# A change to a kernel

A Trainium2 kernel in raw Bass. Each change is traced through the code before it is run; then its result is given, and at the end why.

## The inputs

From the reference program:

~~~python
kernel_name = 'mk_flamingo_gated_d1_seqx_r4_4389c5'
~~~

The reference program's inputs, by name, type and shape:

~~~text
x: float32 [8, 256, 256]
ctx_1024: float32 [8, 256, 256]
mask_BxS2_bf1: bool [8, 256]
mask_BxSxS2_bf1: bool [8, 256, 256]
g_xattn: float32 [1]
g_ffn: float32 [1]
L0_xattn_Wq: float32 [256, 256]
L0_xattn_Wk: float32 [256, 256]
L0_xattn_Wv: float32 [256, 256]
L0_xattn_Wo: float32 [256, 256]
L0_xattn_bo: float32 [256]
L0_ffn_clip_x: float32 [1]
L0_ffn_clip_down: float32 [1]
L0_ffn_w_gate: float32 [704, 256]
L0_ffn_w_up: float32 [704, 256]
L0_ffn_w_down: float32 [256, 704]
~~~

## The kernel

This version passes the check below. Parts that the changes do not touch are left out, as marked.

~~~python
from contextlib import ExitStack
import concourse.bass as bass
from concourse import mybir
P = 128
ALU = mybir.AluOpType
ACT = mybir.ActivationFunctionType
AX = mybir.AxisListType
F32 = mybir.dt.float32
BF16 = mybir.dt.bfloat16
U8 = mybir.dt.uint8
MAGIC = 12582912.0
QMAX = 127.0
MASKED = 1e30
EPS = 1e-5
class Chain:
    def __init__(self, engine, sem):
        self.engine, self.sem, self.base, self.n = engine, sem, 0, 0
    def then(self, instruction):
        instruction.then_inc(self.sem, 1)
        self.n += 1
        return self.base + self.n
    def wait(self):
        self.engine.wait_ge(self.sem, self.base + self.n)
    def step(self, instruction):
        self.then(instruction)
        self.wait()
    def loop(self, i, per_iteration):
        self.before = self.base + self.n
        self.per = per_iteration
        self.base, self.n = self.before + i * per_iteration, 0
    def end(self, iterations):
        assert self.n == self.per, (self.n, self.per)
        self.base, self.n = self.before + iterations * self.per, 0
def flamingo_block(nc, x, ctx_in, mask_rows, mask_full, g_xattn, g_ffn, Wq, Wk, Wv, Wo, bo,
                   clip_x, clip_down, w_gate, w_up, w_down, out):
    B, S, E = x.shape
    I = w_gate.shape[0]
    H = 16
    D = E // H
    EC = E // P
    QC = S // P
    NT = B * QC
    T = B * S
    IC = -(-I // P)
    ILAST = I - (IC - 1) * P
    GROUPS = H // 4
    TERM_GROUPS = ((0, 3, 0), (3, 2, 1), (5, 1, 2))
    HI, MID, LO = (0, 2), (1, 1), (2, 0)
    KR = 6 * D
    KM = KR + 2
    HH = H // 2
    NCH = 4
    CW = T // NCH
    CT = CW // P
    PE_AT = {("pv", 3): H + 1, "max_tr": 1, ("back", 3): H + 3, ("pv", 0): 5, "att_tr": H + 5, "out": H + 7,
             ("pv", 1): 9, "next_max_tr": 9, ("back", 0): 11, ("pv", 2): 13, ("back", 1): 13, ("back", 2): H}
    DVE_AT = {("rec", 0): 12, ("div", 0): 13, ("rec", 1): 14, ("div", 1): 14, ("rec", 2): H, ("div", 2): H + 1,
              ("div", 3): H + 5, ("rec", 3): H + 4, "residual": H + 8, ("stats", 0): H + 10, ("stats", 1): H + 11,
              "means": H + 12}
    ACT_AT = {("ot", 3): H + 1, "max": 1, ("ot", 0): 7, "att": H + 5, ("ot", 1): 11, "next_max": 9, ("ot", 2): 13}
    POOL_CHUNKS, DVE_CHUNKS = (1, 4), (0, 2, 3, 5)
    SCALE = float(D) ** -0.5
    assert E == 2 * P and S == 2 * P and D == 16 and CW == 512
    scratch = nc.dram_tensor("qk_parts", (B, 2, 3, E, S), BF16).ap()
# ... lines 65 to 67 left out
    with ExitStack() as stack:
        def sb(name, shape, dt=F32):
            return stack.enter_context(nc.sbuf_tensor(name, shape, dt))
        def pb(name, shape, dt=F32):
            return stack.enter_context(nc.psum_tensor(name, shape, dt))
        def sem(name):
            return stack.enter_context(nc.semaphore(name))
# ... lines 75 to 107 left out
        mask_all = sb("mask_all", [P, 1])
        full_rows = sb("full_rows", [P, 1], mybir.dt.int32)
        pad_u8 = sb("pad_u8", [NT, P], U8)
        pad_f = sb("pad_f", [NT, P])
# ... lines 112 to 122 left out
        q_st = big[:, 0:words].bitcast(BF16).rearrange("p (a h s) -> p a h s", a=2, h=H)
        k_st = big[:, words:2 * words].bitcast(BF16).rearrange("p (a h s) -> p a h s", a=2, h=H)
        ctx_rows = big[:, 2 * words:2 * words + 2 * QC * E].rearrange("p (a c e) -> p a c e", a=2, c=QC)
        p_buf = big[:, 2 * words:2 * words + HH * QC * S].rearrange("p (h c s) -> p h c s", h=HH, c=QC)
# ... lines 127 to 129 left out
        def part(size, first=False):
            used[0] = size if first else used[0] + size
            assert used[0] <= 8192
            return arena[:, used[0] - size:used[0]]
# ... lines 134 to 162 left out
        stored = sem("stored")
        idents, consts, ones_rows = sem("idents"), sem("consts"), sem("ones_rows")
        w_tr, w_ready = sem("w_tr"), sem("w_ready")
        tanhs, tg_ready = sem("tanhs"), sem("tg_ready")
        mask_ready, pad_ready = sem("mask_ready"), sem("pad_ready")
        gate_ready, carrier = sem("gate_ready"), sem("carrier")
        all_ready, full_counted, full_ready = sem("all_ready"), sem("full_counted"), sem("full_ready")
        stats_done, rstd_done, xn_ready = sem("stats_done"), sem("rstd_done"), sem("xn_ready")
        xt_done, ct_done = sem("xt_done"), sem("ct_done")
        xn_t_ready, ctx_t_ready = sem("xn_t_ready"), sem("ctx_t_ready")
        q_done, k_done, v_done = sem("q_done"), sem("k_done"), sem("v_done")
        hi_done, mid_done, lo_done = sem("hi_done"), sem("mid_done"), sem("lo_done")
        res_done = sem("res_done")
        v_stored = sem("v_stored")
        w_scaled, w_rounded, w_whole = sem("w_scaled"), sem("w_rounded"), sem("w_whole")
        wq_tr, wq_ready = sem("wq_tr"), sem("wq_ready")
        diag_ready, diag_done, wd_scale_ready = sem("diag_ready"), sem("diag_done"), sem("wd_scale_ready")
        a_done, max_done = sem("a_done"), sem("max_done")
        mt_done, mf_done, mp_done = sem("mt_done"), sem("mf_done"), sem("mp_done")
        s_done, exp_done = sem("s_done"), sem("exp_done")
        v_ready = sem("v_ready")
        pv_done, ot_done = sem("pv_done"), sem("ot_done")
        ot_tr, nrm_done = sem("ot_tr"), sem("nrm_done")
        at_tr, at_done = sem("at_tr"), sem("at_done")
        wo_done, x_res_ready, x2_done = sem("wo_done"), sem("x_res_ready"), sem("x2_done")
        means_done, hat_done = sem("means_done"), sem("hat_done")
        row_done = sem("row_done")
        rs2_ready, amax_part, amax_spread, scale_ready = (
            sem("rs2_ready"), sem("amax_part"), sem("amax_spread"), sem("scale_ready"))
        poison_sum, x_over_scale, last_hat = sem("poison_sum"), sem("x_over_scale"), sem("last_hat")
        xq_ready, xq_tr, xq_t_ready = sem("xq_ready"), sem("xq_tr"), sem("xq_t_ready")
        pool_h_done, up_copied, pool_x = sem("pool_h_done"), sem("up_copied"), sem("pool_x")
        gate_done, up_done, silu_done, h_done = sem("gate_done"), sem("up_done"), sem("silu_done"), sem("h_done")
        pad_zero, h_scale_ready = sem("pad_zero"), sem("h_scale_ready")
        y_rounded, y_free, hq_ready = sem("y_rounded"), sem("y_free"), sem("hq_ready")
        down_done, y_scaled, x2_stored = sem("down_done"), sem("y_scaled"), sem("x2_stored")
        out_last, summed = sem("out_last"), sem("summed")
        dve_chain, pool_chain = sem("dve_chain"), sem("pool_chain")
        G, CLIP, TG, EXPC, SIG = (scal[:, n:n + 2] for n in (0, 2, 4, 6, 8))
        AMAX, S_X, INV_X, HMAX, S_H, INV_H, OUT_S, PSUM_, PALL, TMP, TMP2 = (scal[:, n:n + 1] for n in range(10, 21))
        block = stack.enter_context(nc.Block())
        def tiles(b):
            return slice(QC * b, QC * b + QC) if isinstance(b, int) else bass.ds(b * QC, QC)
        def tile(t):
            return slice(t, t + 1) if isinstance(t, int) else bass.ds(t, 1)
        def at_head(places, h, b, p, first=False, ahead=True):
            return [(what, b - 1, 1 - p) if at >= H else (what, b, p) for what, at in places.items()
                    if at == h + H and not first or at == h and (ahead or "next" not in what)]
        def leftover(places):
            return [what for what, at in sorted(places.items(), key=lambda x: x[1]) if at >= H]
        def w_load(queue, n, w):
            queue.dma_start(w_rows[:, n], w.rearrange("(c p) e -> p c e", p=P)).then_inc(w_in[n], 16)
        def ctx_load(queue, b):
            if b >= 2:
                queue.wait_ge(ct_done, b - 1)
            queue.dma_start(ctx_rows[:, b % 2], ctx_dram[:, tiles(b)]).then_inc(c_in[b % 2], 16)
        def product_free(n, c):
            if c in POOL_CHUNKS:
                return pool_h_done, 2 * n + (c // 3 + 1)
            return h_done, 4 * n + (DVE_CHUNKS.index(c) + 1)
        def hats(n):
            return v_all[:, n * CT:(n + 1) * CT].rearrange("p t e -> p (t e)")
        def alone(engine):
            engine.sem_inc(carrier, 1)
        def pairs(engine, first, last, step):
            with engine.Fori(0, (last - first + 1) // 2) as i:
                step(i * 2 + first, first % 2, i)
                step(i * 2 + (first + 1), 1 - first % 2, i)
        @block.sync
        def _(sp):
            def x_load(b):
                if b >= 2:
                    sp.wait_ge(x_in[b % 2], 16 * (b // 2))
                sp.dma_start(x_rows[:, tiles(b)], x_dram[:, tiles(b)]).then_inc(x_in[b % 2], 16)
            for p in range(2):
                sp.sem_inc(parts_out[p], 16)
            x_load(0)
            w_load(sp, 0, Wq)
            x_load(1)
            ctx_load(sp, 1)
            x_load(2)
            x_load(3)
            ctx_load(sp, 2)
            x_load(4)
            ctx_load(sp, 3)
            for n, v in enumerate((g_xattn, g_ffn, clip_x, clip_down)):
                sp.dma_start(scal[:, n:n + 1], v.partition_broadcast(P)).then_inc(small_in, 16)
            sp.dma_start(tg_bo[:], bo.partition_broadcast(P)).then_inc(small_in, 16)
            sp.dma_start(pad_u8[:], mask_rows.rearrange("b (c p) -> (b c) p", p=P)).then_inc(pad_in, 16)
            for g, w in enumerate((w_gate, w_up)):
                sp.dma_start(wgu_rows[:, g, 0:IC - 1],
                              w[0:(IC - 1) * P].rearrange("(c p) e -> p c e", p=P)).then_inc(ffn_w_in, 16)
                sp.dma_start(wgu_rows[0:ILAST, g, IC - 1], w[(IC - 1) * P:I]).then_inc(ffn_w_in, 16)
            sp.dma_start(wd_rows[:], w_down.rearrange("(c p) i -> p c i", p=P)).then_inc(ffn_w_in, 16)
            for b in range(5, B):
                x_load(b)
            w_load(sp, 3, Wo)
            def stack_load(b, p, half):
                h = slice(HH * half, HH * half + HH)
                parts_of = [scratch[tile(b), w].rearrange("a k (d h) s -> (a k d) h s", h=H) for w in range(2)]
                done = stack_in[p][half]
                for at, n, k in TERM_GROUPS:
                    sp.dma_start(q_st[at * D:(at + n) * D, p, h], parts_of[0][0:n * D, h]).then_inc(done, 16)
                    sp.dma_start(k_st[at * D:(at + n) * D, p, h], parts_of[1][k * D:(k + n) * D, h]
                                 ).then_inc(done, 16)
            def max_rows(b, p, half):
                sp.wait_ge(mp_done, 2 * b + half + 1)
                for k in range(2):
                    sp.dma_start(q_st[KR + k:KR + k + 1, p, HH * half:HH * half + HH],
                                 max_parts[:, half, k]).then_inc(max_in[half], 16)
            for b in range(B):
                if b == 7:
                    max_rows(0, 0, 0)
                sp.wait_ge(mid_done, 2 * b + 2)
                sp.wait_ge(lo_done, 2 * b + 2)
                sp.dma_start(scratch[b].rearrange("w k (c p) s -> p (w k c) s", p=P),
                             parts[:, b % 2].rearrange("p w k (c s) -> p (w k c) s", c=EC)
                             ).then_inc(parts_out[b % 2], 16)
                if b + 4 < B:
                    ctx_load(sp, b + 4)
                if 2 <= b <= 5:
                    first, half = divmod(b - 2, 2)
                    sp.wait_ge(parts_out[first], 32)
                    stack_load(first, first, half)
            for p in range(2):
                sp.wait_ge(parts_out[p], 16 + 16 * B // 2)
            def step(b, p, i=None, ahead=True, after=True):
                max_rows(b, p, 1)
                if after:
                    sp.wait_ge(s_done, H * b + HH)
                    stack_load(b + 2, p, 0)
                if ahead:
                    max_rows(b + 1, 1 - p, 0)
                if after:
                    sp.wait_ge(s_done, H * b + H)
                    stack_load(b + 2, p, 1)
            step(0, 0)
            step(1, 1)
            pairs(sp, 2, 5, step)
            step(6, 0, after=False)
            step(7, 1, ahead=False, after=False)
            sp.wait_ge(scale_ready, 1)
            for b in range(B - 1):
                sp.wait_ge(x2_done, b + 1)
                sp.dma_start(out_dram[:, tiles(b)], x_rows[:, tiles(b)]).then_inc(x2_stored, 16)
            sp.wait_ge(out_last, 1)
            sp.dma_start(out_dram[:, tiles(B - 1)], x_rows[:, tiles(B - 1)]).then_inc(stored, 16)
            sp.wait_ge(stored, 16)
            sp.wait_ge(summed, 16 * (B - 1))
        @block.gpsimd
        def _(pool):
            chain = Chain(pool, pool_chain)
            pool.memset(ident_f[:], 0.0).then_inc(idents, 1)
            pool.memset(ident_b[:], 0.0).then_inc(idents, 1)
            pool.wait_ge(idents, 2)
            for m in (ident_f, ident_b):
                pool.affine_select(out=m[:], in_=m[:], compare_op=ALU.not_equal, fill=1.0, base=0,
                                   pattern=[[-1, P]], channel_multiplier=1).then_inc(idents, 1)
            chain.step(pool.memset(minus_half[:], -0.5))
            pool.sem_inc(rs2_ready, 1)
            pool.memset(wd_t[ILAST:P, IC - 1], 0.0).then_inc(pad_zero, 1)
            pool.wait_ge(pad_zero, 1)
            def rstd(y, var, v, t, out):
                alone(pool)
                chain.step(pool.tensor_scalar(v, var, EPS, None, ALU.add))
                chain.step(pool.tensor_tensor(y, v, minus_half[:], ALU.pow))
                chain.step(pool.tensor_tensor(t, v, y, ALU.mult))
                chain.step(pool.tensor_tensor(v, t, y, ALU.mult))
                alone(pool)
                chain.step(pool.tensor_scalar(t, v, -0.5, 1.5, ALU.mult, ALU.add))
                alone(pool)
                return pool.tensor_tensor(out, y, t, ALU.mult)
            def project_rstd(b, p, i=None):
                pool.wait_ge(stats_done, b + 1)
                rstd(rs1[:, p], mv1[:, p, :, 1], newton[:, 0], newton[:, 1], rs1[:, p]).then_inc(rstd_done, 1)
            def lo_parts(b, p):
                for w in range(2):
                    pool.wait_ge(mid_done, 2 * b + w + 1)
                    pool.tensor_tensor(parts[:, p, w, LO[w]], resid[:, p, w], parts[:, p, w, MID[w]],
                                       ALU.subtract).then_inc(lo_done, 1)
            def project(b, p, i=None):
                project_rstd(b + 3, 1 - p)
                lo_parts(b, p)
            for b in range(3):
                project_rstd(b, b % 2)
            pool.wait_ge(rstd_done, 3)
            pool.memset(k_st[KR:KM].rearrange("r a h s -> r (a h s)").bitcast(mybir.dt.uint32), 0x3F803F80
                        ).then_inc(ones_rows, 1)
            pool.wait_ge(ones_rows, 1)
            with pool.Fori(0, 2) as i:
                chain.loop(i, 10)
                project(i * 2, 0)
                project(i * 2 + 1, 1)
            chain.end(2)
            def v_copy(b, p):
                alone(pool)
                pool.tensor_copy(v_cur[:, p, :, :, 0:D],
                                 v_all[:, tiles(b)].rearrange("p c (h d) -> p c h d", h=H)).then_inc(v_ready, 1)
            def max_split(b, half):
                pool.wait_ge(mf_done, 2 * b + half + 1)
                alone(pool)
                chain.step(pool.tensor_copy(max_parts[:, half, 0], max_f[:, half]))
                pool.tensor_tensor(max_parts[:, half, 1], max_f[:, half], max_parts[:, half, 0],
                                   ALU.subtract).then_inc(mp_done, 1)
            def second_rstd(b):
                pool.wait_ge(means_done, b + 1)
                alone(pool)
                rstd(newton[:, 2], mv2_now[:, :, 1], newton[:, 0], newton[:, 1], rs2[:, tiles(b)]).then_inc(rs2_ready, 1)
            def hat(b):
                pool.wait_ge(v_ready, b + 1)
                pool.wait_ge(rs2_ready, b + 2)
                for c in range(QC):
                    t = tile(b * QC + c)
                    done = pool.tensor_scalar(v_all[:, t].squeeze(1), x_rows[:, t].squeeze(1), mv2_now[:, c, 0:1],
                                              rs2[:, t], ALU.subtract, ALU.mult)
                done.then_inc(hat_done, 1)
            def step(b, p, i=None, first=False, early=False, ahead=True):
                if not first:
                    pool.wait_ge(max_in[1], 32 * b)
                max_split(b, 1)
                pool.tensor_tensor(x_rows[:, tiles(b)], x_rows[:, tiles(b)],
                                   tg_bo[:].unsqueeze(1).to_broadcast([P, QC, E]), ALU.add
                                   ).then_inc(x_res_ready, 1)
                if ahead:
                    if not first:
                        pool.wait_ge(pv_done, GROUPS * b)
                    v_copy(b + 1, 1 - p)
                if not early:
                    hat(b - 2)
                if ahead:
                    pool.wait_ge(max_in[0], 32 * (b + 1))
                    max_split(b + 1, 0)
                if not first:
                    second_rstd(b - 1)
            project(4, 0)
            lo_parts(5, 1)
            pool.wait_ge(v_stored, 2)
            pool.wait_ge(consts, 1)
            v_copy(0, 0)
            lo_parts(6, 0)
            max_split(0, 0)
            lo_parts(7, 1)
            pool.wait_ge(tg_ready, 1)
            pool.wait_ge(v_stored, B + 1)
            step(0, 0, first=True, early=True)
            step(1, 1, early=True)
            for b in range(2, B - 1):
                step(b, b % 2)
            step(7, 1, ahead=False)
            hat(B - 2)
            second_rstd(B - 1)
            pool.wait_ge(rs2_ready, B + 1)
            pool.wait_ge(pv_done, GROUPS * B)
            pool.memset(h_all[ILAST:P, IC - 1], 0.0).then_inc(pad_zero, 1)
            pool.wait_ge(pad_zero, 2)
            def over_scale(n):
                pool.tensor_scalar(xq[:, n % 2].rearrange("p t e -> p (t e)"), hats(n), INV_X, MAGIC, ALU.mult, ALU.add
                                   ).then_inc(pool_x, 1)
            pool.wait_ge(scale_ready, 1)
            pool.wait_ge(last_hat, 1)
            pool.wait_ge(xq_ready, 1)
            over_scale(2)
            for n in range(NCH):
                for m, c in enumerate(POOL_CHUNKS):
                    pool.wait_ge(silu_done, n * IC + c + 4)
                    pool.wait_ge(up_copied, 2 * n + m + 1)
                    pool.tensor_tensor(h_all[:, c, n * CW:(n + 1) * CW], up_scaled[:], silu[:, 1], ALU.mult
                                       ).then_inc(pool_h_done, 1)
                    if n == 0 and m == 0:
                        pool.wait_ge(xq_ready, 2)
                        over_scale(3)
            pool.wait_ge(x2_stored, 16 * (B - 1))
            for b in range(B - 1):
                pool.wait_ge(y_scaled, b + 5)
                pool.dma_start(out_dram[:, tiles(b)], v_all[:, tiles(b)], accum_op=ALU.add).then_inc(summed, 16)
        @block.scalar
        def _(act):
            ctx_load(act, 0)
            w_load(act, 1, Wk)
            w_load(act, 2, Wv)
            act.dma_start(mask_u8[:], mask_full.rearrange("b (c p) s -> p (b c) s", p=P)).then_inc(mask_in, 16)
            act.sem_inc(silu_done, 3)
            def weight_copy(n):
                act.wait_ge(w_tr, n + 1)
                src = spare[n % 2][:].rearrange("p (c f) -> p c f", c=EC)
                if n < 2:
                    for c in range(EC):
                        done = act.activation(w_t[:, n, c].rearrange("p (d h) -> p d h", d=D),
                                              src[:, c].rearrange("p (h d) -> p d h", d=D), ACT.Copy)
                else:
                    done = act.activation(w_t[:, n], src, ACT.Copy)
                done.then_inc(w_ready, 1)
            def xt_copy(b, p):
                act.wait_ge(xt_done, b + 1)
                act.activation(xn_t[:, p], bank_b[:, p], ACT.Copy).then_inc(xn_t_ready, 1)
            def project(b, p, j, ahead=True, pieces=(0, 0, 0), middle=None):
                for w, done in enumerate((q_done, k_done)):
                    act.wait_ge(done, b + 1)
                    if w == 0:
                        act.wait_ge(parts_out[p], 16 * j + 16)
                    act.activation(parts[:, p, w, HI[w]], bank_a[:, w], ACT.Copy).then_inc(hi_done, 1)
                    if w == 0:
                        if middle:
                            middle()
                        round_weights(pieces[0], pieces[1])
                for w in range(2):
                    act.wait_ge(res_done, 2 * b + w + 3)
                    act.activation(parts[:, p, w, MID[w]], resid[:, p, w], ACT.Copy).then_inc(mid_done, 1)
                    if w == 0:
                        act.wait_ge(v_done, b + 1)
                        act.activation(v_all[:, tiles(b)], bank_o[:].rearrange("p (c e) -> p c e", c=QC), ACT.Copy
                                       ).then_inc(v_stored, 1)
                if ahead:
                    xt_copy(b + 2, p)
                round_weights(pieces[1], pieces[2])
            for n in range(2):
                weight_copy(n)
            xt_copy(0, 0)
            weight_copy(2)
            xt_copy(1, 1)
            act.wait_ge(consts, 3)
            def max_copy(b, half, start=False):
                act.wait_ge(mt_done, 2 * b + half + 1)
                if not start:
                    act.wait_ge(mp_done, 2 * b + half - 1)
                act.activation(max_f[:, half], bank_m[0:HH, 0:S], ACT.Copy).then_inc(mf_done, 1)
            weight_pieces = [(wgu_rows[0:r, g, c], g * IC + c, r) for g in range(2) for c in range(IC)
                             for r in [P if c < IC - 1 else ILAST]]
            weight_pieces += [(wd_rows[:, c], 2 * IC + c, P) for c in range(EC)]
            def round_weights(first, last):
                if last > first:
                    act.wait_ge(w_scaled, 1)
                for rows, n, r in weight_pieces[first:last]:
                    act.activation(rows, rows, ACT.Identity, scale=w_inv[0:r, n:n + 1], bias=magic[0:r]
                                   ).then_inc(w_rounded, 1)
            def mask_biases(b):
                act.wait_ge(mask_in, 16)
                t = bass.ds(b * (2 * QC), 2 * QC)
                act.activation(mask_bias[:, t], mask_u8[:, t], ACT.Identity, scale=MASKED, bias=minus_masked[:]
                               ).then_inc(mask_ready, 1)
            def project_and_mask(b, p, j):
                project(b, p, j)
                mask_biases(b)
            pairs(act, 0, 3, project_and_mask)
            act.wait_ge(small_in, 80)
            act.activation(TG, G, ACT.Tanh).then_inc(tanhs, 1)
            act.activation(EXPC, CLIP, ACT.Exp, scale=-1.0).then_inc(tanhs, 1)
            weight_copy(3)
            project(4, 0, 2)
            act.wait_ge(ffn_w_in, 80)
            project(5, 1, 2, pieces=(0, 1, 2))
            project(6, 0, 3, ahead=False, pieces=(2, 3, 5))
            project(7, 1, 3, ahead=False, pieces=(5, 6, 8), middle=lambda: max_copy(0, 0, True))
            def exp(b, h, start):
                act.wait_ge(s_done, H * b + h + 1)
                if not (start and h < HH):
                    act.wait_ge(pv_done, GROUPS * b + h // 4 - 1)
                act.activation(p_buf[:, h % HH], bank_a[:, h % 2].rearrange("p (c s) -> p c s", c=QC), ACT.Exp,
                               scale=SCALE).then_inc(exp_done, 1)
            def ot_copy(b, g, start=False):
                act.wait_ge(pv_done, GROUPS * b + g + 1)
                if not start:
                    act.wait_ge(ot_tr, GROUPS * b + g - 1)
                act.activation(o_t[:, g % 2], bank_o[:, 0:S], ACT.Copy).then_inc(ot_done, 1)
            def att_copy(b):
                act.wait_ge(at_tr, b + 1)
                act.activation(att_t[:], bank_m[:].rearrange("p (c s) -> p c s", c=EC), ACT.Copy
                               ).then_inc(at_done, 1)
            def ffn_weights(n):
# ... lines 532 to 546 left out
            def other(what, b, start=False):
                if what == "max":
                    max_copy(b, 1, start)
                elif what == "next_max":
                    max_copy(b + 1, 0)
                elif what == "att":
                    att_copy(b)
                else:
                    ot_copy(b, what[1], start and what[1] < 2)
            def step(b, p, i=None, first=False, ahead=True):
                for h in range(H):
                    exp(b, h, first)
                    for what, of, _ in at_head(ACT_AT, h, b, p, first, ahead):
                        other(what, of, first)
                    if h == 3 and 1 <= b < 7:
                        round_weights(b + 7, b + 8)
                    if not ahead and h >= HH:
                        ffn_weights(h - HH)
# ... lines 565 to 581 left out
            def xq_copy(n):
                act.wait_ge(xq_tr, n + 1)
                act.activation(xq_t[:, :, bass.ds(n * CW, CW)],
                               bank_m[:].bitcast(BF16).rearrange("p (k t) -> p k t", k=EC), ACT.Copy
                               ).then_inc(xq_t_ready, 1)
# ... lines 587 to 614 left out
        def _(dve):
# ... lines 616 to 622 left out
            def stats(b, p, j):
                dve.wait_ge(x_in[p], j * 16 + 16)
                alone(dve)
                for c in range(QC):
                    chain.then(dve.bn_stats(stats1[:, p, c], x_rows[:, tile(b * QC + c)]))
                chain.wait()
                alone(dve)
                for c in range(QC):
                    done = dve.bn_aggr(mv1[:, p, c], stats1[:, p, c])
                done.then_inc(stats_done, 1)
            def normalise(b, p):
                dve.wait_ge(rstd_done, b + 1)
                for c in range(QC):
                    done = dve.tensor_scalar(xn[:, p, c], x_rows[:, tile(b * QC + c)].squeeze(1),
                                             mv1[:, p, c, 0:1], rs1[:, p, c:c + 1], ALU.subtract, ALU.mult)
                done.then_inc(xn_ready, 1)
            def ctx_copy(b, p):
                dve.wait_ge(ct_done, b + 1)
                dve.tensor_copy(ctx_t[:, p], bank_b[:, 2 + p]).then_inc(ctx_t_ready, 1)
            def maxima(b, p, h, bank):
                dve.wait_ge(a_done, H * b + h + 1)
                dve.tensor_reduce(neg_max[:, p, :, h], bank.rearrange("p (c s) -> p c s", c=QC),
                                  axis=AX.X, op=ALU.max, negate=True).then_inc(max_done, 1)
            def project(b, p, j, xs=True, st=True):
                if xs:
                    normalise(b + 2, p)
                if st:
                    stats(b + 3, 1 - p, j + 1 + p)
                for w in range(2):
                    dve.wait_ge(hi_done, 2 * b + w + 1)
                    dve.tensor_tensor(resid[:, p, w], bank_a[:, w], parts[:, p, w, HI[w]], ALU.subtract
                                      ).then_inc(res_done, 1)
                if xs:
                    ctx_copy(b + 2, p)
            def mask_sums(n):
                dve.wait_ge(mask_in, 16)
                t = bass.ds(n * (NT // 4), NT // 4)
                chain.then(dve.tensor_reduce(mask_sum[:, t], mask_u8[:, t], axis=AX.X, op=ALU.add))
            def weight_amax(g):
                dve.wait_ge(ffn_w_in, 80)
                chain.then(dve.tensor_reduce(w_amax[:, bass.ds(g * IC, IC - 1)], wgu_rows[:, tile(g), 0:IC - 1].squeeze(1),
                                             axis=AX.X, op=ALU.max, apply_absolute_value=True))
                chain.then(dve.tensor_reduce(w_amax[0:ILAST, bass.ds(g * IC + (IC - 1), 1)],
                                             wgu_rows[0:ILAST, tile(g), IC - 1].squeeze(1),
                                             axis=AX.X, op=ALU.max, apply_absolute_value=True))
# ... lines 668 to 704 left out
            def project_and_maxima(b, p, first):
                for w in range(2):
                    maxima(0, 0, first + 2 * w, bank_b[:, 2 * w])
                    maxima(0, 0, first + 2 * w + 1, bank_b[:, 2 * w + 1])
                    dve.wait_ge(hi_done, 2 * b + w + 1)
                    dve.tensor_tensor(resid[:, p, w], bank_a[:, w], parts[:, p, w, HI[w]], ALU.subtract
                                      ).then_inc(res_done, 1)
                for h in range(first + 4, first + HH):
                    maxima(0, 0, h, bank_b[:, h % 4])
# ... lines 714 to 716 left out
            def reciprocals(b, g):
                dve.wait_ge(ot_tr, GROUPS * b + g + 1)
                chain.then(dve.reciprocal(rec[:, g % 2], rows[:, :, :, D]))
            def divide(b, p, g):
                chain.wait()
                dve.tensor_tensor(att[:, p, :, 4 * D * g:4 * D * (g + 1)].rearrange("p c (h d) -> p c h d", h=4),
                                  rows[:, :, :, 0:D],
                                  rec[:, g % 2].unsqueeze(3).to_broadcast([P, QC, 4, D]), ALU.mult
                                  ).then_inc(nrm_done, 1)
            def residual(b):
                dve.wait_ge(x_res_ready, b + 1)
                dve.wait_ge(wo_done, b + 1)
                for c in range(QC):
                    t = tile(b * QC + c)
                    done = dve.scalar_tensor_tensor(x_rows[:, t].squeeze(1), bank_m[:, c * E:(c + 1) * E],
                                                    gate_x[:, t], x_rows[:, t].squeeze(1), ALU.mult, ALU.add)
                done.then_inc(x2_done, 1)
            def row_stats(b, c):
                dve.wait_ge(x2_done, b + 1)
                alone(dve)
                chain.then(dve.bn_stats(stats2[:, c], x_rows[:, tile(b * QC + c)]))
            def row_means(b):
                chain.wait()
                if isinstance(b, int):
                    dve.wait_ge(rs2_ready, b + 1)
                    if b:
                        dve.wait_ge(hat_done, b)
                else:
                    dve.wait_ge(hat_done, b)
                alone(dve)
                for c in range(QC):
                    done = dve.bn_aggr(mv2_now[:, c], stats2[:, c])
                done.then_inc(means_done, 1)
            def row_maxima(b):
                dve.wait_ge(hat_done, b + 1)
                dve.tensor_reduce(row_max[:, tiles(b)], v_all[:, tiles(b)], axis=AX.X, op=ALU.max,
                                  apply_absolute_value=True).then_inc(row_done, 1)
            def last_row_maxima():
                dve.wait_ge(means_done, B)
                dve.wait_ge(v_ready, B)
                for c in range(QC):
                    chain.then(dve.tensor_scalar(v_all[:, (B - 1) * QC + c], x_rows[:, (B - 1) * QC + c], mv2_now[:, c, 0:1], None,
                                                 ALU.subtract))
                chain.wait()
                dve.tensor_reduce(row_max[:, tiles(B - 1)], v_all[:, tiles(B - 1)], axis=AX.X, op=ALU.max, apply_absolute_value=True
                                  ).then_inc(row_done, 1)
# ... lines 763 to 779 left out
            def other(what, b, p):
                if what == "residual":
                    residual(b)
                elif what == "means":
                    row_means(b)
                elif what[0] == "stats":
                    row_stats(b, what[1])
                elif what[0] == "rec":
                    reciprocals(b, what[1])
                else:
                    divide(b, p, what[1])
            def step(b, p, first=False, early=False, ahead=True):
                for h in range(H):
                    for what, of, q in at_head(DVE_AT, h, b, p, first):
                        other(what, of, q)
                    if h == H - 2 and not early:
                        row_maxima(b - 2)
                    if ahead:
                        maxima(b + 1, 1 - p, h, bank_b[:, h % 4])
                    elif h % 2:
                        whole_weights(h // 2)
# ... lines 801 to 828 left out
            def quantise(n, a):
                dve.wait_ge(xq_tr, n)
                if isinstance(n, int):
                    dve.wait_ge(x_over_scale, 1)
                else:
                    dve.wait_ge(pool_x, n - 1)
                chain.then(dve.tensor_scalar(xq_b[:], xq[:, tile(a)].squeeze(1), -MAGIC, QMAX, ALU.add, ALU.min))
            def clip():
                chain.wait()
                dve.tensor_scalar(xq_b[:], xq_b[:], -QMAX - 1, None, ALU.max).then_inc(xq_ready, 1)
# ... lines 839 to 846 left out
            def h_maximum(n, c):
                r, u = (P if c < IC - 1 else ILAST), n * IC + c
                if c in POOL_CHUNKS:
                    dve.wait_ge(pool_h_done, 2 * n + c // 3 + 2)
                else:
                    dve.wait_ge(h_done, 4 * n + DVE_CHUNKS.index(c) + 3)
                chain.then(dve.tensor_reduce(h_max[0:r, tile(u)], h_all[0:r, c, bass.ds(n * CW, CW)], axis=AX.X, op=ALU.max,
                                             apply_absolute_value=True))
# ... lines 855 to 885 left out
                def round_tile(i):
                    dve.wait_ge(y_rounded, i + 1)
                    dve.tensor_scalar(hq[:, :, i * P:(i + 1) * P], h_round[:, i % CT], -MAGIC, None, ALU.add
                                      ).then_inc(y_free, 1)
                def clip_tile(i):
                    t = slice(i * P, (i + 1) * P)
                    dve.wait_ge(y_free, i + CT + 1)
                    dve.tensor_scalar(hq[:, :, t], hq[:, :, t], QMAX, -QMAX - 1, ALU.min, ALU.max
                                      ).then_inc(hq_ready, 1)
# ... lines 895 to 902 left out
            def scale_down(b):
                if b == 0:
                    chain.wait()
                dve.wait_ge(down_done, b + 1)
                dve.tensor_tensor(v_all[:, tiles(b)], bank_b[:, b % 4].rearrange("p (c e) -> p c e", c=QC),
                                  wd_scale[:].unsqueeze(1).to_broadcast([P, QC, E]), ALU.mult
                                  ).then_inc(y_scaled, 1)
# ... lines 910 to 919 left out
        def _(pe):
            mm, tr = nc.tensor.matmul, nc.tensor.transpose
            pe.wait_ge(idents, 4)
            def weight_tr(n):
                pe.wait_ge(w_in[n], 16)
                for k in range(EC):
                    for f in range(EC):
                        done = tr(spare[n % 2][:, k * E + f * P:k * E + (f + 1) * P],
                                  w_rows[:, n, f, k * P:(k + 1) * P], ident_f[:])
                done.then_inc(w_tr, 1)
# ... lines 930 to 942 left out
            def max_tr(b, p, half, used):
                pe.wait_ge(*used)
                pe.wait_ge(max_done, H * b + HH * (half + 1))
                for c in range(QC):
                    done = tr(bank_m[0:HH, c * P:(c + 1) * P], neg_max[:, p, c, HH * half:HH * (half + 1)],
                              ident_f[:])
                done.then_inc(mt_done, 1)
                return mf_done, 2 * b + half + 1
            def early_scores(h, masked):
                if h % HH == 0:
                    pe.wait_ge(stack_in[0][h // HH], 96)
                if h == 0:
                    pe.wait_ge(xn_t_ready, B)
                    pe.wait_ge(ctx_t_ready, B)
                    if masked:
                        pe.wait_ge(mask_ready, B // 2)
                if h >= 4:
                    pe.wait_ge(max_done, h - 3)
                for c in range(QC):
                    to = bank_b[:, h % 4, c * S:(c + 1) * S]
                    done = mm(to, q_st[0:KR, 0, h, c * P:(c + 1) * P], k_st[0:KR, 0, h], start=True, stop=not masked)
                    if masked:
                        done = mm(to, ident_b[:], mask_bias[:, c], start=False, stop=True)
                done.then_inc(a_done, 1)
            def project(b, p, j, ahead=True, between=None):
                for w, (src, ready, done) in enumerate(((xn_t, xn_t_ready, q_done), (ctx_t, ctx_t_ready, k_done))):
                    pe.wait_ge(ready, b + 1)
                    pe.wait_ge(res_done, 2 * b + w + 1)
                    for f in range(EC):
                        for k in range(EC):
                            last = mm(bank_a[:, w, f * S:(f + 1) * S], w_t[:, w, k, f * P:(f + 1) * P],
                                      src[:, p, k * S:(k + 1) * S], start=(k == 0), stop=(k == EC - 1))
                        if f == EC - 1:
                            last.then_inc(done, 1)
                        if between:
                            between(2 * w + f)
                pe.wait_ge(v_stored, b + 1)
                for c in range(QC):
                    for k in range(EC):
                        last = mm(bank_o[:, c * E:(c + 1) * E], ctx_t[:, p, k * S + c * P:k * S + (c + 1) * P],
                                  w_t[:, 2, k], start=(k == 0), stop=(k == EC - 1))
                    if c == QC - 1:
                        last.then_inc(v_done, 1)
                    if between:
                        between(4 + c)
                if ahead:
                    x_tr(b + 2, p, j + 1)
            weight_tr(0)
            weight_tr(1)
            x_tr(0, 0, 0)
            pe.wait_ge(w_ready, 1)
            weight_tr(2)
            x_tr(1, 1, 0)
            pe.wait_ge(w_ready, 3)
            with pe.Fori(0, 2) as i:
                project(i * 2, 0, i)
                project(i * 2 + 1, 1, i)
            weight_tr(3)
            project(4, 0, 2)
            pe.wait_ge(pad_ready, 1)
            pe.wait_ge(all_ready, 1)
            pe.wait_ge(w_ready, 4)
            tr(bank_m[:, 0:NT], pad_f[:], ident_f[0:NT, 0:NT])
            mm(bank_m[:, NT:NT + 1], ones_f[:], mask_all[:], start=True, stop=True).then_inc(full_counted, 1)
            project(5, 1, 2)
            def project_and_scores(b, p, j, first, masked):
                def scores(n):
                    early_scores(first + n, masked)
                    if first and n == 1:
                        max_tr(0, 0, 0, (full_ready, 1))
                project(b, p, j, ahead=False, between=scores)
                for n in range(6, HH):
                    scores(n)
            def ffn_weights(n):
                if n == 0:
                    pe.wait_ge(w_whole, 1)
                    pe.wait_ge(max_done, B * H)
                bank = bank_b[:, n % 2].bitcast(BF16)
                if n >= 2:
                    pe.wait_ge(wq_ready, n - 1)
                if n < 6:
                    g = n // 3
                    for k in range(EC):
                        for a in range(2):
                            c = 2 * (n % 3) + a
                            r = P if c < IC - 1 else ILAST
                            done = tr(bank[:, (2 * k + a) * P:(2 * k + a) * P + r],
                                      wgu_b[0:r, g, c, k * P:(k + 1) * P], ident_b[0:r, 0:r])
                else:
                    cs = ((0, 1), (2, 3), (4,), (5,))[n - 6]
                    for a, c in enumerate(cs):
                        r = P if c < IC - 1 else ILAST
                        for f in range(EC):
                            done = tr(bank[0:r, a * E + f * P:a * E + (f + 1) * P],
                                      wd_b[:, f, c * P:c * P + r], ident_b[:])
                done.then_inc(wq_tr, 1)
            def attend(masked):
                def scores_for_max(b, p, j, h):
                    if h % HH == 0:
                        pe.wait_ge(stack_in[p][h // HH], 96 * j + 96)
                    pe.wait_ge(max_done, H * b + h - 3)
                    for c in range(QC):
                        to = bank_b[:, h % 4, c * S:(c + 1) * S]
                        done = mm(to, q_st[0:KR, p, h, c * P:(c + 1) * P], k_st[0:KR, p, h], start=True,
                                  stop=not masked)
                        if masked:
                            done = mm(to, ident_b[:], mask_bias[:, tile(b * QC + c)].squeeze(1), start=False, stop=True)
                    done.then_inc(a_done, 1)
                def scores_for_exp(b, p, h, start=False):
                    if h % HH == 0:
                        pe.wait_ge(max_in[h // HH], 32 * b + 32)
                    if not (start and h < 2):
                        pe.wait_ge(exp_done, H * b + h - 1)
                    for k in range(QC):
                        to = bank_a[:, h % 2, k * S:(k + 1) * S]
                        done = mm(to, k_st[0:KM, p, h, k * P:(k + 1) * P], q_st[0:KM, p, h], start=True,
                                  stop=not masked)
                        for c in range(QC if masked else 0):
                            done = mm(to[:, c * P:(c + 1) * P],
                                      mask_bias[:, tile(b * QC + c), k * P:(k + 1) * P].squeeze(1), ident_b[:],
                                      start=False, stop=(c == QC - 1))
                    done.then_inc(s_done, 1)
                def product_with_v(b, p, g, start=False):
                    if g == 0:
                        pe.wait_ge(v_ready, b + 1)
                    pe.wait_ge(exp_done, H * b + 4 * g + 4)
                    if not start:
                        pe.wait_ge(ot_done, GROUPS * b + g)
                    for k in range(QC):
                        for n in range(4):
                            h = 4 * g + n
                            done = mm(bank_o[n * 2 * D:(n + 1) * 2 * D, 0:S], v_cur[:, p, k, h],
                                      p_buf[:, h % HH, k], start=(k == 0), stop=(k == QC - 1))
                    done.then_inc(pv_done, 1)
                def back_tr(b, g, used):
                    pe.wait_ge(*used)
                    pe.wait_ge(ot_done, GROUPS * b + g + 1)
                    for c in range(QC):
                        done = tr(bank_m[:, c * P:(c + 1) * P], o_t[:, g % 2, c * P:(c + 1) * P], ident_f[:])
                    done.then_inc(ot_tr, 1)
                    return nrm_done, GROUPS * b + g + 1
                def att_tr(b, p, used):
                    pe.wait_ge(*used)
                    for f in range(EC):
                        for c in range(QC):
                            done = tr(bank_m[:, f * S + c * P:f * S + (c + 1) * P],
                                      att[:, p, c, f * P:(f + 1) * P], ident_f[:])
                    done.then_inc(at_tr, 1)
                    return at_done, b + 1
                def project_out(b, used):
                    pe.wait_ge(*used)
                    pe.wait_ge(at_done, b + 1)
                    for c in range(QC):
                        for f in range(EC):
                            done = mm(bank_m[:, c * E:(c + 1) * E], att_t[:, f, c * P:(c + 1) * P], w_t[:, 3, f],
                                      start=(f == 0), stop=(f == EC - 1))
                    done.then_inc(wo_done, 1)
                    return x2_done, b + 1
                def other(what, b, p, used, start=False):
                    if what == "max_tr":
                        return max_tr(b, p, 1, used)
                    if what == "next_max_tr":
                        return max_tr(b + 1, 1 - p, 0, used)
                    if what == "att_tr":
                        return att_tr(b, p, used)
                    if what == "out":
                        return project_out(b, used)
                    if what[0] == "back":
                        return back_tr(b, what[1], used)
                    product_with_v(b, p, what[1], start and what[1] == 0)
                    return used
                def step(b, p, j, used, first=False, ahead=True):
                    for h in range(H):
                        scores_for_exp(b, p, h, first)
                        if ahead:
                            scores_for_max(b + 1, 1 - p, j + p, h)
                        for what, of, q in at_head(PE_AT, h, b, p, first, ahead):
                            used = other(what, of, q, used, first)
                        if not ahead and h >= H // 2:
                            ffn_weights(h - H // 2)
                    return used
                def last_used(b):
                    at, what = max((at, what) for what, at in PE_AT.items() if what[0] == "back" and at < H)
                    return nrm_done, GROUPS * (b - 1) + what[1] + 1
                project_and_scores(6, 0, 3, 0, masked)
                project_and_scores(7, 1, 3, HH, masked)
                pe.wait_ge(ones_rows, 1)
                pe.wait_ge(res_done, 2 * B + 2)
                pe.wait_ge(v_stored, B + 1)
                used = step(0, 0, 0, (mf_done, 1), first=True)
                with pe.Fori(0, 3) as i:
                    b = i * 2 + 1
                    used = step(b, 1, i, last_used(b))
                    used = step(b + 1, 0, i + 1, used)
                used = step(7, 1, 3, last_used(7), ahead=False)
                for what in leftover(PE_AT):
                    used = other(what, 7, 1, used)
                    if what == ("back", 3):
                        ffn_weights(8)
                        ffn_weights(9)
                return used
            pe.wait_ge(full_ready, 1)
            full = pe.value_load(full_rows[0:1, 0:1], min_val=0, max_val=P * S)
            with pe.If(full == P * S):
                used = attend(False)
            with pe.Else():
                attend(True)
            pe.wait_ge(*used)
            def spread(to, column):
                return tr(to, column.to_broadcast([P, P]), ident_f[:])
            pe.wait_ge(diag_ready, 1)
            pe.wait_ge(poison_sum, 1)
            mm(bank_o[:, 0:E], ones_f[:], wd_diag[:].rearrange("p c e -> p (c e)"), start=True, stop=True)
            spread(bank_o[:, E:E + P], PSUM_).then_inc(diag_done, 1)
            pe.wait_ge(wq_ready, 10)
            pe.wait_ge(amax_part, 1)
            spread(bank_m[:, 0:P], TMP).then_inc(amax_spread, 1)
            pe.wait_ge(wd_scale_ready, 1)
            def xq_transpose(n):
                pe.wait_ge(xq_ready, n + 1)
                bank = bank_m[:].bitcast(BF16)
                for k in range(EC):
                    for t in range(CT):
                        done = tr(bank[:, k * CW + t * P:k * CW + (t + 1) * P], xq_b[:, t, k * P:(k + 1) * P],
                                  ident_b[:])
                done.then_inc(xq_tr, 1)
            xq_transpose(0)
            up_banks = (bank_b[:, 3], bank_a[:, 0], bank_a[:, 1])
            def gate_up(n, ahead=True):
                pe.wait_ge(xq_t_ready, n + 1)
                for c in range(IC):
                    r, u = (P if c < IC - 1 else ILAST), n * IC + c
                    for g, (to, free, done) in enumerate((
                            (bank_b[0:r, c % 3], (silu_done, u + 1), gate_done),
                            (up_banks[c % 3][0:r], product_free(n, c), up_done))):
                        pe.wait_ge(*free)
                        alone(pe)
                        for k in range(EC):
                            last = mm(to, wgu_t[:, g, k, c * P:c * P + r], xq_t[:, k, bass.ds(n * CW, CW)],
                                      start=(k == 0), stop=(k == EC - 1))
                        last.then_inc(done, 1)
                    if ahead and c == 2:
                        xq_transpose(n + 1)
            with pe.Fori(0, NCH - 1) as n:
                gate_up(n)
            gate_up(NCH - 1, ahead=False)
            pe.wait_ge(amax_part, 2)
            spread(bank_m[:, 0:P], TMP2).then_inc(amax_spread, 1)
            def down(n, p, i=None):
                for q in range(2):
                    b = n * 2 + q
                    pe.wait_ge(y_scaled, b + 1)
                    for c in range(QC):
                        pe.wait_ge(hq_ready, b * QC + c + 1)
                        for f in range(IC):
                            last = mm(bank_b[:, 2 * p + q, c * E:(c + 1) * E],
                                      hq[:, f, bass.ds(b * S + c * P, P)], wd_t[:, f],
                                      start=(f == 0), stop=(f == IC - 1))
                    last.then_inc(down_done, 1)
            pe.wait_ge(pad_zero, 2)
            pairs(pe, 0, 3, down)
_INS = ['x', 'ctx_1024', 'mask_BxS2_bf1', 'mask_BxSxS2_bf1', 'g_xattn', 'g_ffn', 'L0_xattn_Wq', 'L0_xattn_Wk',
        'L0_xattn_Wv', 'L0_xattn_Wo', 'L0_xattn_bo', 'L0_ffn_clip_x', 'L0_ffn_clip_down', 'L0_ffn_w_gate',
        'L0_ffn_w_up', 'L0_ffn_w_down']
def kernel(**inputs):
    import numpy as _np
    import concourse.bacc as _bacc
    from concourse import mybir as _mybir
    from concourse.bass_utils import run_bass_kernel_spmd as _run
    nc = _bacc.Bacc("TRN2", target_bir_lowering=False, num_devices=1)
    arrays, args = {}, []
    for name in _INS:
        a = _np.ascontiguousarray(inputs[name])
        if a.dtype == _np.bool_:
            a = a.view(_np.uint8)
        arrays[f"in_{name}"] = a
        args.append(nc.dram_tensor(f"in_{name}", a.shape, _mybir.dt.from_np(a.dtype), kind="ExternalInput").ap())
    shape = inputs['x'].shape
    out = nc.dram_tensor("out_0", shape, _mybir.dt.float32, kind="ExternalOutput").ap()
    flamingo_block(nc, *args, out)
    r = _run(nc, [arrays], core_ids=[0])
    return r.results[0]["out_0"]
~~~

## The check

Each version is built for the chip and then run in the instruction-level simulator with its race detector on. The run must end, and the outputs must be finite and agree with the reference within bounds. A version can fail by a data race, a semaphore race, a deadlock, NaN or inf, wrong values, a read of memory that it has not written, or a refusal by the build. The simulator fills memory that was never written with NaN and refuses most reads of bytes that still belong to an earlier tile. The race detector takes semaphore waits and drains, with what follows from them, as order. Queue order serves between TensorE's matmuls and transposes, except in the row-tile case below; on another engine it does not order a compute instruction's write after an earlier compute instruction's read, whatever the distance. It also counts as data races, when nothing orders them, two engines on one PSUM bank and 32-partition quadrant, reads included; two matmuls from different row tiles of one tiling mode into one bank and quadrant; and two Pool instructions in which different Q7 cores both read or both write the same 16 partitions, the cores being counted from each operand's start partition. A wait on an engine's compute instruction covers its earlier compute instructions. Most reads of SBUF or PSUM bytes last written under another tensor's name are refused, padding included.

## Change 1, to the kernel above

~~~diff
--- before.py
+++ after.py
@@ -345,10 +345,12 @@
                 lo_parts(b, p)
             for b in range(3):
                 project_rstd(b, b % 2)
+                if b < 2:
+                    pool.wait_ge(rstd_done, b + 1)
+                    pool.memset(k_st[KR:KM, b].rearrange("r h s -> r (h s)").bitcast(mybir.dt.uint32), 0x3F803F80
+                                ).then_inc(ones_rows, 1)
+                    pool.wait_ge(ones_rows, b + 1)
             pool.wait_ge(rstd_done, 3)
-            pool.memset(k_st[KR:KM].rearrange("r a h s -> r (a h s)").bitcast(mybir.dt.uint32), 0x3F803F80
-                        ).then_inc(ones_rows, 1)
-            pool.wait_ge(ones_rows, 1)
             with pool.Fori(0, 2) as i:
                 chain.loop(i, 10)
                 project(i * 2, 0)
@@ -1126,7 +1128,7 @@
                     return nrm_done, GROUPS * (b - 1) + what[1] + 1
                 project_and_scores(6, 0, 3, 0, masked)
                 project_and_scores(7, 1, 3, HH, masked)
-                pe.wait_ge(ones_rows, 1)
+                pe.wait_ge(ones_rows, 2)
                 pe.wait_ge(res_done, 2 * B + 2)
                 pe.wait_ge(v_stored, B + 1)
                 used = step(0, 0, 0, (mf_done, 1), first=True)
~~~

### Trace

1. Hunks.
   - Hunk 1 (Pool prologue): the single memset of `k_st[KR:KM]`, both `a` slots, becomes two memsets. One is of `k_st[KR:KM, 0]` after `project_rstd(0, 0)`, the other of `k_st[KR:KM, 1]` after `project_rstd(1, 1)`. Each has a `rstd_done` wait before it and a `ones_rows` wait after it. The wait `rstd_done, 3` stays.
   - Hunk 2 (PE): `ones_rows, 1` becomes `ones_rows, 2`.

2. Shapes and coverage. `D = 16` gives `KR = 96` and `KM = 98`. `k_st` is `[P, 2, 16, 256]` bf16. `k_st[96:98, b]` is `[2, 16, 256]`, rearranged to `[2, 4096]` bf16 and bitcast to `[2, 2048]` uint32. Slot 1 begins 4096 bf16 elements (8192 bytes) into the view, so it is 4-byte aligned. The start partition is 96 and the inner run is contiguous. `0x3F803F80` is two bf16 ones. The two trips cover both slots, the same bytes as the old 8192-element memset. Pool writing SBUF is legal, and no new space is taken.

3. Pool loop by hand.
   - b=0: wait `stats_done` 1; rstd ends with `rstd_done` = 1; wait 1; memset slot 0; `ones_rows` = 1; wait 1.
   - b=1: wait `stats_done` 2; `rstd_done` = 2; wait 2; memset slot 1; `ones_rows` = 2; wait 2.
   - b=2: `project_rstd(2, 0)` with no memset, then wait `rstd_done` 3, then the Fori.

   Every wait on Pool names an increment already issued by Pool itself, so no cycle comes from them.

4. Do different Q7 cores collide on partitions 96 to 111? Counted from the operand's start, the memset at 96 runs on the first core, while rstd's full-height outputs put those partitions on core 6. The last rstd write is `pool.tensor_tensor(out, y, t, ALU.mult)` with `rstd_done`, and `pool.wait_ge(rstd_done, b + 1)` finishes it and everything before it. The next rstd's first write, to `newton[:, 0]`, comes after `pool.wait_ge(ones_rows, b + 1)`. The Trainium skill says consecutive Pool instructions are not a barrier between cores, so both waits are needed, and both are present. The earlier memset of `wd_t[ILAST:P, IC - 1]` is closed by `pad_zero, 1`.

5. After b=1, is anything lost from the old tail? The old wait on `ones_rows` stood just before the Fori. The last memset now precedes `project_rstd(2, 0)` and is waited at 2. The last rstd write is waited by `rstd_done, 3`. Thus `lo_parts` and the rstd in the loop start with both complete.

6. Chain counts. The memsets increment only `ones_rows`. One rstd takes five `chain.step` calls, and two per iteration give 10, matching `chain.loop(i, 10)`. Before the loop the base count, 1 plus 15, is unchanged. `newton` and `rs1` use is the same, with more waits than before.

7. Can an early memset overwrite or race with another user of those bytes? The `stack_load` writes on `k_st` reach at most `(at + n) * D = (5 + 1) * 16 = 96` exclusive, so rows 96 and 97 are untouched. `early_scores` and `scores_for_max` read `k_st[0:KR]`. `ctx_rows` and `p_buf` start at `2 * words`, past slot 1. In `max_rows` the writes go to `q_st`, a different column range. Early occupants of the declarations left out would have to be finished by the old memset. Weight loads and `weight_tr` name `w_rows`, not `k_st`, and no printed chain depended on that later point. The `arena` holds projection data while the ones rows must persist; its declaration is left out, but no printed line puts a user into rows 96:98 of this range.

8. Readers. `scores_for_exp` reads `k_st[0:KM, p, h]` in both slots. PE is the only other waiter, and it waits for 2 before `step(0, 0, ...)`. Would a wait of 1 have been met by slot 0 alone? Yes, but the new line asks for 2, which only the second memset supplies. Both branches of the `If` run this same line inside `attend`. Neither Pool memset waits on PE's attention phase, so 2 is always reached.

9. Is `ones_rows` a semaphore race? Increment 2 is issued only after Pool's wait for 1 has been met, so Pool's wait 1 can be met only by increment 1. Values 1 and 2 are each supplied uniquely. The added waits on `rstd_done` likewise see increments from Pool alone, in strict sequence.

10. Could the delay deadlock DVE? DVE's `normalise(0)` waits for `rstd_done` 1, already raised before memset 0. Memset 0 waits for nothing from DVE, so `project_rstd(1, 1)` is only later in time.

11. Forecast: a pass. The riskiest new access is the memset on partitions 96 and 97 between two rstd computations on other cores. It is closed by `pool.wait_ge(rstd_done, b + 1)` before and `pool.wait_ge(ones_rows, b + 1)` after, and PE by `pe.wait_ge(ones_rows, 2)`. The remaining doubt is an unseen early user of that part of `big`.

Verdict before the run: it passes the check (chance of passing: 92 in 100).

### Result

The version passed the check.

## Why change 1 passed

A near version failed with a data race:

~~~text
RaceCondition: Serialization hazard (Pool instruction with Q7 core 6 writing SBUF partitions 96-111 then Pool instruction with Q7 core 0 writing SBUF partitions 96-111): the earlier instruction is Pool instruction #17 and engine Pool is only synchronized with Pool instructions through #16 when the current instruction issues; two Q7 cores both reading, or both writing, the same 16 SBUF partitions at the same time can corrupt data and hang the Pool engine (seen on trn2 hardware). Make the Pool engine wait for the earlier instruction's completion before it issues the current one.
Earlier instruction:
[cut]
~~~

From that version to this one:

~~~diff
--- before.py
+++ after.py
@@ -347,7 +347,9 @@
                 project_rstd(b, b % 2)
                 if b < 2:
+                    pool.wait_ge(rstd_done, b + 1)
                     pool.memset(k_st[KR:KM, b].rearrange("r h s -> r (h s)").bitcast(mybir.dt.uint32), 0x3F803F80
                                 ).then_inc(ones_rows, 1)
-            pool.wait_ge(ones_rows, 2)
+                    pool.wait_ge(ones_rows, b + 1)
+            pool.wait_ge(rstd_done, 3)
             with pool.Fori(0, 2) as i:
                 chain.loop(i, 10)
~~~

The likeliest break was in the Pool prologue. The memset of `k_st[KR:KM, b]` starts at partition 96. Counted from its operand's start, core 0 writes 96-111. The rstd instructions start at partition 0, so their core 6 writes 96-111.

Queue order does not separate Q7 cores. The message states this, and so does the Trainium skill's GPSIMD reference, which says that consecutive Pool instructions are not a barrier between cores.

`pool.wait_ge(rstd_done, b + 1)` makes the rstd's last `pool.tensor_tensor(out, y, t, ALU.mult)` complete before the memset issues. The near version lacked that line. Its message names core 6, then core 0, on 96-111, with Pool instruction #17 not yet waited for and Pool synchronized only through #16. That fits the last multiply, the one rstd write without a `chain.step`; the pair is likely that multiply and the slot 0 memset, since the instruction text is cut.

The opposite order, memset then the next rstd's first write, is closed by `pool.wait_ge(ones_rows, b + 1)` inside the loop. The near version waited only after the loop. A fault from that alone was not run.

The kernel before the change was protected by `pool.wait_ge(rstd_done, 3)` before its single memset and `pool.wait_ge(ones_rows, 1)` after it. PE's `pe.wait_ge(ones_rows, 2)` covers both slots.

On a chip. No chip run of this version is shown, and a pass in the simulator leaves that open.

The trace in hindsight. The forecast was right. Step 4 decided it: it found the core 6 against core 0 overlap and named both waits.

Step 10 says "Memset 0 waits for nothing from DVE". False: it follows `project_rstd(0, 0)`, which waits for `stats_done` 1, a DVE increment. Step 3 has the same slip: "Every wait on Pool names an increment already issued by Pool itself" is false for the `stats_done` waits that it lists, and holds only for the `rstd_done` and `ones_rows` waits. The no-deadlock result stands: `stats(b, p, j)` as printed waits only for `x_in` and for DVE's own chain, and the run ended, although the DVE lines that call it first are left out.

Step 7 rests partly on left-out declarations. "Early occupants ... would have to be finished by the old memset" does not show they are finished by the new, earlier ones. The pass settles that doubt for the simulator only.

The recounts hold: 2048 uint32 per slot, rows up to 96, five chained steps per rstd, 10 per iteration, 1 plus 15 before the loop.

To carry over. When a Pool instruction starting at a nonzero partition is moved between full-height Pool instructions, map the cores from each operand's start, and check for a completion wait on both sides. Here the last unchained write before the memset was the one to look at.
